# A change to a kernel

A Trainium2 kernel in Tile for eight cores. Each change is traced through the code before it is run; then its result is given, and at the end why.

## The inputs

From the reference program:

~~~python
kernel_name = 'mk_adj_preln_d4_adj_r2_ef943c'
~~~

The reference program's inputs, by name, type and shape, before any split over the cores:

~~~text
x: bfloat16 [8192, 64]
adj: bfloat16 [8192, 8192]
L0_gnn_u: bfloat16 [8192, 64]
L1_gnn_W: bfloat16 [128, 64]
L1_gnn_b: bfloat16 [64]
L2_gnn_W: bfloat16 [64, 64]
L3_gnn_W: bfloat16 [64, 128]
~~~

## The kernel

This version passes the check below.

~~~python
import concourse.tile as tile
from concourse import mybir
from concourse.masks import make_identity
F32 = mybir.dt.float32
BF16 = mybir.dt.bfloat16
ACT = mybir.ActivationFunctionType
ALU = mybir.AluOpType
NP = 4
LN_EPS = 1e-5
L2_EPS = 1e-12
KEEP_T = 0.1
GATHER = "R (g c) f -> S (R c) g f"
TINY = 1e-30
def input_shard_spec():
    rows = ("core_a", "core_b", "hbm")
    return {"x": (rows, None), "adj": (rows, None), "L0_gnn_u": (rows, None)}
def kernel(tc: tile.TileContext, ins: dict, outs: list) -> None:
    nc = tc.nc
    x_d, adj_d, u_d = ins["x"], ins["adj"], ins["L0_gnn_u"]
    w1_d, b1_d, w2_d, w3_d = ins["L1_gnn_W"], ins["L1_gnn_b"], ins["L2_gnn_W"], ins["L3_gnn_W"]
    out_d = outs[0]
    from contextlib import ExitStack
    with ExitStack() as st:
        cst = st.enter_context(tc.sbuf_pool(name="cst", bufs=1))
        big = st.enter_context(tc.sbuf_pool(name="big", bufs=1))
        wk = st.enter_context(tc.sbuf_pool(name="wk", bufs=2))
        st_stage = st.enter_context(ExitStack())
        stage = st_stage.enter_context(tc.sbuf_pool(name="stage", bufs=3))
        ps_t = st.enter_context(tc.psum_pool(name="ps_t", bufs=1))
        ps_y = st.enter_context(tc.psum_pool(name="ps_y", bufs=1))
        ps_z = st.enter_context(tc.psum_pool(name="ps_z", bufs=3))
        E = mybir.EngineType
        st.enter_context(tc.manual_schedule(engines={E.PE, E.DVE, E.Activation, E.SP, E.Pool}))
        xb = cst.tile([128, 2 * NP, 65], BF16, name="xb")
        ub = cst.tile([128, NP, 2, 64], BF16, name="ub")
        rows = "(p q s) f -> q p (s f)"
        nc.gpsimd.memset(xb[:, :, 64:65], 1.0)
        xb_v = xb[:].rearrange("q (p s) f -> q s p f", s=2)
        x_v = x_d[:, :].rearrange("(p q s) f -> q s p f", p=NP, s=2)
        for s in range(2):
            nc.scalar.dma_start(out=xb_v[:, s, :, 0:64], in_=x_v[:, s])
        nc.scalar.dma_start(out=ub[:].rearrange("q p s f -> q p (s f)"), in_=u_d[:, :].rearrange(rows, p=NP, s=2))
        T = [big.tile([128, 32, 256], F32, name=f"T{p}") for p in range(NP)]
        Tb = [t[:].bitcast(BF16).rearrange("k w (i e) -> k w i e", e=2) for t in T]
        h0_all = big.tile([128, 8, NP, 2, 65], BF16, name="h0_all")
        hA = [[big.tile([128, 8, 2, 64], BF16, name=f"hA{l}_{p}") for p in range(NP)] for l in range(3)]
        eps = cst.tile([128, 1], F32, name="eps")
        nc.gpsimd.memset(eps[:], LN_EPS)
        warm = cst.tile([128, 1], F32, name="warm")
        nc.scalar.sqrt(warm[:], eps[:])
        id32 = cst.tile([128, 128], F32, name="id32")
        make_identity(nc, id32[:])
        idb = cst.tile([128, 128], BF16, name="idb")
        nc.gpsimd.tensor_copy(idb[:], id32[:])
        shared = [h0_all[:]] + [t[:] for l in hA for t in l]
        st_cc = st.enter_context(ExitStack())
        cc = st_cc.enter_context(
            tc.collective(replica_groups=[list(range(8))], shared_outs=shared, sems=3 + 3 * NP)
        )
        sem_i = [0]
        def share(dst_tile, dst, src, pat, **sizes):
            s = cc.sems[sem_i[0]]
            sem_i[0] += 1
            inc = cc.remote_dma_broadcast_einops(dst, src, remote_sem=s, repeat=pat, sizes=sizes or None)
            cc.wait_inc(s, inc, acquire=[dst_tile])
        w1b = cst.tile([128, 64], BF16, name="w1b")
        w1a = cst.tile([65, 64], BF16, name="w1a")
        w2s = cst.tile([128, 64], BF16, name="w2s")
        w3n = cst.tile([64, 3, 64], BF16, name="w3n")
        w3b = cst.tile([128, 64], BF16, name="w3b")
        w3a = cst.tile([64, 64], BF16, name="w3a")
        w_loads = [(w1a[0:64, :], w1_d[0:64, :]), (w1a[64:65, :], b1_d[None, :]), (w3n[:, 0, :], w3_d[:, 0:64])]
        for hlf in range(2):
            w_loads.append((w1b[64 * hlf:64 * hlf + 64, :], w1_d[64:128, :]))
            w_loads.append((w2s[64 * hlf:64 * hlf + 64, :], w2_d[:, :]))
            w_loads.append((w3n[:, 1 + hlf, :], w3_d[:, 64:128]))
        adj_v = adj_d[:, :].rearrange("(p b i s) (k c) -> p s b k i c", p=NP, b=4, s=2, k=4)
        stages = {}
        def load(c):
            p, t, half = c // 4, (c // 2) % 2, c % 2
            sg = stages[c] = stage.tile([128, 2, 1024], F32, name="sg")
            if c >= 15:
                for bb in range(2):
                    for k in (0, 2):
                        nc.sync.dma_start(out=sg[32 * k:32 * k + 32, bb, :].bitcast(BF16), in_=adj_v[p, t, 2 * half + bb, k])
            else:
                for k in range(4):
                    nc.sync.dma_start(
                        out=sg[32 * k:32 * k + 32].bitcast(BF16),
                        in_=adj_v[p, t, 2 * half:2 * half + 2, k].rearrange("b i c -> i b c"),
                    )
            if c >= 2 and w_loads:
                dst, s = w_loads.pop(0)
                nc.sync.dma_start(out=dst, in_=s)
        def load_act(c):
            p, t, half = c // 4, (c // 2) % 2, c % 2
            if c >= 15:
                for bb in range(2):
                    for k in (1, 3):
                        nc.scalar.dma_start(out=stages[c][32 * k:32 * k + 32, bb, :].bitcast(BF16), in_=adj_v[p, t, 2 * half + bb, k])
        def tr(c, bb):
            p, t, half = c // 4, (c // 2) % 2, c % 2
            i0 = 128 * t + 32 * (2 * half + bb)
            src = stages[c][:, bb, :].rearrange("q (h w c) -> q w h c", h=2, w=32)
            n = 2 if (c, bb) == (15, 1) else 1
            for k in range(n):
                ws = slice(32 // n * k, 32 // n * (k + 1))
                nc.vector.transpose(T[p][:, ws, i0:i0 + 32], src[:, ws])
        def ln_stats(xs, n):
            bs = wk.tile([128, n, 6], F32, name=f"bs{n}")
            mv = wk.tile([128, n, 2], F32, name=f"mv{n}")
            for k in range(n):
                nc.vector.bn_stats(bs[:, k, :], xs[:, k, :])
            for k in range(n):
                nc.vector.bn_aggr(mv[:, k, :], bs[:, k, :])
            return mv
        def ln_sd(mv, n):
            sd = wk.tile([128, n], F32, name=f"sd{n}")
            nc.scalar.activation(sd[:], mv[:, :, 1], ACT.Sqrt, bias=eps[:, 0:1])
            return sd
        def ln_center(xs, mv, n):
            xm = wk.tile([128, n, 64], F32, name=f"xm{n}")
            nc.vector.tensor_tensor(xm[:], xs, mv[:, :, 0:1].broadcast_to([128, n, 64]), op=ALU.subtract)
            return xm
        def ln_scale(dst, xm, sd, n, scale=None):
            rs = wk.tile([128, n, 1], F32, name=f"rs{n}")
            nc.vector.reciprocal(rs[:, :, 0], sd[:])
            if scale is not None:
                nc.vector.tensor_tensor(rs[:, :, 0], rs[:, :, 0], scale, op=ALU.mult)
            nc.vector.scalar_tensor_tensor(dst, xm[:], 0.0, rs[:].broadcast_to([128, n, 64]), op0=ALU.max, op1=ALU.mult)
        keep = cst.tile([128, 8, 64], F32, name="keep")
        h0 = cst.tile([128, 8, 65], BF16, name="h0")
        nc.gpsimd.memset(h0[:, :, 64:65], 1.0)
        xs_all = cst.tile([128, 2 * NP, 65], F32, name="xs_all")
        xs = [xs_all[:, 2 * p:2 * p + 2, 0:64] for p in range(NP)]
        for c in range(3):
            load(c)
        xb8 = xb[:, :, 0:64]
        mv = ln_stats(xb8, 8)
        sd = ln_sd(mv, 8)
        nc.vector.tensor_scalar(keep[:], ub[:].rearrange("q p s f -> q (p s) f"), KEEP_T, 1.0 / (1.0 - KEEP_T), op0=ALU.is_ge, op1=ALU.mult)
        hx = xs_all[:, :, 0:64]
        nc.vector.tensor_tensor(hx, xb8, mv[:, :, 0:1].broadcast_to([128, 8, 64]), op=ALU.subtract)
        nc.vector.scalar_tensor_tensor(hx, hx, 0.0, keep[:], op0=ALU.max, op1=ALU.mult)
        rs = cst.tile([128, 8, 1], F32, name="rs0")
        nc.vector.reciprocal(rs[:, :, 0], sd[:])
        nc.vector.tensor_tensor(h0[:, :, 0:64], hx, rs[:].broadcast_to([128, 8, 64]), op=ALU.mult)
        share(h0_all[:], h0_all[:].rearrange("k g p e f -> k g (p e f)"), h0[:].rearrange("q k f -> q (k f)"), GATHER, g=8)
        degc = [cst.tile([128, 2], F32, name=f"degc{p}") for p in range(NP)]
        d1 = [xs_all[:, 2 * p:2 * p + 2, 64] for p in range(NP)]
        e2 = [cst.tile([128, 2], F32, name=f"e2{p}") for p in range(NP)]
        dinv = [cst.tile([128, 2], F32, name=f"dinv{p}") for p in range(NP)]
        rdeg = [cst.tile([128, 2], F32, name=f"rdeg{p}") for p in range(NP)]
        ho = [[cst.tile([128, 2, 64], BF16, name=f"ho{l}_{p}") for p in range(NP)] for l in range(3)]
        dh = {}
        sbd = [cst.tile([65, 2, 128], BF16, name=f"sbd{p}") for p in range(NP)]
        c3 = [keep[:, 2 * p:2 * p + 2, :] for p in range(NP)]
        yP = {}
        zP = {}
        v = {}
        def share_h(l, p):
            share(hA[l][p][:], hA[l][p][:].rearrange("k g e f -> k g (e f)"), ho[l][p][:].rearrange("q s f -> q (s f)"), GATHER, g=8)
        def share_tile(p, t):
            share(hA[0][p][:, :, t, :], hA[0][p][:, :, t, :], ho[0][p][:, t, :], GATHER, g=8)
        def y_tile(l, p):
            if (l, p) not in yP:
                yP[l, p] = ps_y.tile([128, 256], F32, name=f"y{p}", tag=f"y{p}")
            return yP[l, p]
        started = set()
        def mm_unit(l, jp, ip, last=False, mid=None, half=None, js=None):
            y = y_tile(l, ip)
            lo, hi = (0, 256) if half is None else (128 * half, 128 * half + 128)
            blocks = [(g, e) for g in range(8) for e in range(2) if js is None or e == js]
            for n, (g, e) in enumerate(blocks):
                if n == 6 and mid is not None:
                    mid()
                s = n % 2
                first = (l, ip, s) not in started
                started.add((l, ip, s))
                nc.tensor.matmul(
                    y[64 * s:64 * s + 64, lo:hi],
                    hA[l][jp][:, g, e, :],
                    Tb[ip][:, 8 * jp + g, lo:hi, e],
                    start=first,
                    stop=last and n + 2 >= len(blocks),
                    skip_group_check=True,
                )
        def self_unit(l, ip):
            y = y_tile(l, ip)
            for s in range(2):
                assert (l, ip, s) in started
                nc.tensor.matmul(
                    y[64 * s:64 * s + 64, 128 * s:128 * s + 128], ho[l][ip][:, s, :], idb[:],
                    start=False, stop=False, skip_group_check=True,
                )
        def z_self_t(sb, src, width):
            pt = ps_t.tile([128, 2, 128], BF16, name="ptz", tag="tr")
            for t in range(2):
                nc.tensor.transpose(pt[0:width, t, :], src[:, t, :], idb[:])
            nc.scalar.copy(sb[0:width], pt[0:width])
        def z_self_m(sb, z, w, width, start):
            for t in range(2):
                nc.tensor.matmul(z[:, t, :], sb[0:width, t, :], w[:], start=start and t == 0, stop=False, skip_group_check=True)
        def y_copy(l, p):
            ysb = v["ysb", p] = wk.tile([128, 256], BF16, name="ysb")
            y = y_tile(l, p)
            nc.scalar.copy(ysb[:], y[:])
        def z_mm(z, p, w, start):
            for t in range(2):
                nc.tensor.matmul(z[:, t, :], v["ysb", p][:, 128 * t:128 * t + 128], w[:], start=start and t == 0, stop=True, skip_group_check=True)
        pls = {}
        def l0_mm(p, t):
            if t == 0 or p >= 2:
                pls[p, t] = ps_z.tile([128, 2, 65], F32, name="pl", tag="z")
            else:
                pls[p, t] = pls[p, 0]
            pl = pls[p, t]
            nc.tensor.matmul(pl[:, t, :], idb[:], xb[:, 2 * p + t, :], start=t == 0 or p >= 2, stop=False, skip_group_check=True)
            for w in range(32):
                jp, g = divmod(w, 8)
                for e in range(2):
                    nc.tensor.matmul(
                        pl[:, t, :],
                        Tb[p][:, w, 128 * t:128 * t + 128, e],
                        h0_all[:, g, jp, e, :],
                        start=False,
                        stop=w == 31 and e == 1,
                        skip_group_check=True,
                    )
        def l0_b(p, t, n):
            k = 2 * p + t
            pl = pls[p, t][:, t:t + n, :]
            v["mv", p, t] = mv = ln_stats(pl[:, :, 0:64], n)
            v["sd", p, t] = ln_sd(mv, n)
            if p < 2:
                nc.scalar.copy(xs_all[:, k:k + n, :], pl)
                xm = v["xm", p, t] = wk.tile([128, n, 64], F32, name=f"xm{n}")
                nc.gpsimd.tensor_tensor(xm[:], xs_all[:, k:k + n, 0:64], mv[:, :, 0:1].broadcast_to([128, n, 64]), op=ALU.subtract)
            else:
                v["xm", p, t] = ln_center(pl[:, :, 0:64], mv, n)
                nc.scalar.copy(xs_all[:, k:k + n, :], pl)
        def l0_s(p, t, n):
            ln_scale(ho[0][p][:, t:t + n, :], v["xm", p, t], v["sd", p, t], n)
            if n == 2:
                share_h(0, p)
            else:
                share_tile(p, t)
        sqd = [cst.tile([128, 2], F32, name=f"sqd{p}") for p in range(NP)]
        pos = [cst.tile([128, 2], F32, name=f"pos{p}") for p in range(NP)]
        def l0_c(p):
            g = nc.gpsimd
            dh[p] = wk.tile([128, 2, 65], BF16, name="dh")
            g.tensor_scalar(degc[p][:], d1[p], 1.0, None, op0=ALU.max)
            g.tensor_copy(dh[p][:, :, 64], degc[p][:])
            g.tensor_scalar(sqd[p][:], d1[p], TINY, None, op0=ALU.max)
            ec = wk.tile([128, 2], F32, name="ec")
            g.tensor_scalar(ec[:], degc[p][:], L2_EPS, None, op0=ALU.mult)
            g.tensor_tensor(e2[p][:], ec[:], ec[:], op=ALU.mult)
            g.tensor_scalar(pos[p][:], d1[p], 0.0, None, op0=ALU.is_gt)
            for t in range(2):
                nc.scalar.activation(dh[p][:, t, 0:64], ho[0][p][:, t, :], ACT.Copy, scale=degc[p][:, t:t + 1])
            nc.scalar.sqrt(sqd[p][:], sqd[p][:])
        def l0_d(p):
            nc.vector.reciprocal(rdeg[p][:], d1[p])
            nc.vector.reciprocal(sqd[p][:], sqd[p][:])
            nc.vector.tensor_tensor(dinv[p][:], sqd[p][:], pos[p][:], op=ALU.mult)
        def l1_pre(p):
            l0_c(p)
            z_self_t(sbd[p], dh[p], 65)
        def l1_z0(p):
            z = zP[0, p] = ps_z.tile([128, 2, 64], F32, name="z1", tag="z")
            z_self_m(sbd[p], z, w1a, 65, True)
        def l1_z(p):
            z_mm(zP[0, p], p, w1b, False)
        def w3_prep():
            pt = ps_t.tile([128, 2, 128], BF16, name="pt", tag="tr")
            nc.tensor.transpose(pt[:, 0, 0:64], w3n[:, 1:3, :].rearrange("o h f -> o (h f)"), idb[0:64, 0:64])
            nc.tensor.transpose(pt[0:64, 1, 0:64], w3n[:, 0, :], idb[0:64, 0:64])
            nc.scalar.copy(w3b[:], pt[:, 0, 0:64])
            nc.scalar.copy(w3a[:], pt[0:64, 1, 0:64])
        plan = {}
        def at(c, bb, f, *a):
            plan.setdefault((c, bb), []).append(lambda: f(*a))
        for p in range(NP):
            c = 4 * p
            at(c + 1, 1, l0_mm, p, 0)
            at(c + 3, 1, l0_mm, p, 1)
            if p < 2:
                at(c + 4, 1, l0_b, p, 0, 2)
                at(c + 5, 0, l0_s, p, 0, 2)
                at(c + 6, 1, l1_pre, p)
            elif p == 2:
                at(c + 3, 0, l0_b, p, 0, 1)
                at(c + 3, 1, l0_s, p, 0, 1)
                at(c + 4, 1, l0_b, p, 1, 1)
                at(c + 5, 0, l0_s, p, 1, 1)
                at(c + 6, 1, l1_pre, p)
        u = lambda c, bb, jp, ip: at(c, bb, mm_unit, 0, jp, ip)
        u(6, 0, 0, 0), u(8, 0, 0, 1)
        u(10, 0, 1, 0), u(10, 1, 1, 1)
        at(12, 0, mm_unit, 0, 0, 2)
        at(12, 0, mm_unit, 0, 1, 2)
        for ip in range(3):
            at(12, 1, lambda ip=ip: mm_unit(0, 2, ip, js=0))
        at(13, 1, lambda: mm_unit(0, 0, 3, half=0))
        at(14, 0, lambda: mm_unit(0, 1, 3, half=0))
        at(14, 0, lambda: mm_unit(0, 2, 3, js=0, half=0))
        at(14, 1, lambda: mm_unit(0, 2, 0, js=1))
        at(15, 0, lambda: mm_unit(0, 2, 1, js=1))
        at(11, 0, w3_prep)
        for c in range(16):
            for bb in range(2):
                tr(c, bb)
                if bb == 1 and c + 3 < 16:
                    load(c + 3)
                for f in plan.get((c, bb), []):
                    f()
                if bb == 1 and c + 3 < 16:
                    load_act(c + 3)
        l0_b(3, 0, 1)
        l0_s(3, 0, 1)
        l0_b(3, 1, 1)
        l0_s(3, 1, 1)
        mm_unit(0, 2, 2, js=1)
        mm_unit(0, 2, 3, js=1, half=0)
        mm_unit(0, 0, 3, half=1)
        mm_unit(0, 1, 3, half=1)
        for p in range(3):
            self_unit(0, p)
        for p in range(3):
            l1_z0(p)
        mm_unit(0, 3, 0, js=0)
        for p in range(3):
            l0_d(p)
        l0_c(3)
        l0_d(3)
        st_stage.close()
        def l1_r(p):
            o = v["o", p] = wk.tile([128, 2, 64], F32, name="o1")
            for k in range(2):
                nc.scalar.activation(o[:, k, :], zP[0, p][:, k, :], ACT.Relu)
        def l1_a(p):
            z, o = zP[0, p], v["o", p]
            ss = v["ss", p] = wk.tile([128, 2], F32, name="ss")
            jk = wk.tile([128, 2, 64], F32, name="jk")
            for k in range(2):
                nc.vector.scalar_tensor_tensor(jk[:, k, :], z[:, k, :], 0.0, o[:, k, :], op0=ALU.max, op1=ALU.mult, accum_out=ss[:, k:k + 1])
            nc.vector.tensor_tensor(ss[:], ss[:], e2[p][:], op=ALU.max)
        def l1_q(p):
            ss = v["ss", p]
            nc.scalar.sqrt(ss[:], ss[:])
        def l1_b(p):
            o, ss = v["o", p], v["ss", p]
            nc.vector.reciprocal(ss[:], ss[:])
            for k in range(2):
                nc.vector.scalar_tensor_tensor(xs[p][:, k, :], o[:, k, :], ss[:, k:k + 1], xs[p][:, k, :], op0=ALU.mult, op1=ALU.add)
        def ln_a(p):
            v["mv", p] = mv = ln_stats(xs[p], 2)
            v["sd", p] = ln_sd(mv, 2)
        def ln_b(l, p, scale=None):
            if scale is None:
                xm = ln_center(xs[p], v["mv", p], 2)
            else:
                xm = wk.tile([128, 2, 64], F32, name="xm2")
                for k in range(2):
                    nc.vector.tensor_scalar(xm[:, k, :], xs[p][:, k, :], v["mv", p][:, k, 0:1], scale[:, k:k + 1], op0=ALU.subtract, op1=ALU.mult)
            ln_scale(ho[l][p][:], xm, v["sd", p], 2)
            share_h(l, p)
        def l1_n(p):
            ln_b(1, p, dinv[p][:])
        mm_unit(0, 3, 0, js=1, last=True)
        y_copy(0, 0)
        mm_unit(0, 3, 1, js=0, mid=lambda: l1_z(0))
        l1_r(0)
        mm_unit(0, 3, 1, js=1, last=True)
        l1_a(0)
        l1_q(0)
        y_copy(0, 1)
        l1_b(0)
        mm_unit(0, 3, 2, js=0)
        mm_unit(0, 3, 2, js=1, last=True, mid=lambda: l1_z(1))
        l1_r(1)
        y_copy(0, 2)
        ln_a(0)
        l1_n(0)
        mm_unit(0, 2, 3, half=1)
        self_unit(0, 3)
        z_self_t(sbd[3], dh[3], 65)
        mm_unit(0, 3, 3, last=True, mid=lambda: l1_z(2))
        l1_r(2)
        y_copy(0, 3)
        l1_a(1)
        l1_q(1)
        l1_z0(3)
        l1_z(3)
        l1_b(1)
        ln_a(1)
        for p in range(1, NP):
            if p < 3:
                if p == 1:
                    l1_r(3)
                l1_a(p + 1)
                l1_q(p + 1)
            l1_n(p)
            if p < 3:
                l1_b(p + 1)
                ln_a(p + 1)
        def l2_a(p):
            z = zP[1, p]
            for k in range(2):
                nc.vector.scalar_tensor_tensor(xs[p][:, k, :], z[:, 0, k, :], dinv[p][:, k:k + 1], xs[p][:, k, :], op0=ALU.mult, op1=ALU.add)
            ln_a(p)
            ln_b(2, p)
        def l2_c(p):
            v["sbz", p] = wk.tile([64, 2, 128], BF16, name="sbz")
            z_self_t(v["sbz", p], ho[2][p], 64)
        def l2_d(p):
            z = zP[1, p]
            z_self_m(v["sbz", p], z[:, 1], w3a, 64, False)
            nc.vector.tensor_tensor(c3[p], z[:, 1], xs[p][:], op=ALU.add)
        def l2_z(p):
            zP[1, p] = ps_z.tile([128, 2, 2, 64], F32, name="z2", tag="z")
            z_mm(zP[1, p][:, 0], p, w2s, True)
        for jp in range(2):
            for ip in range(NP):
                mm_unit(1, jp, ip)
        for ip in range(NP):
            mm_unit(1, 2, ip)
            if ip > 0:
                l2_z(ip - 1)
                l2_a(ip - 1)
            if ip > 1:
                l2_c(ip - 2)
            if ip > 2:
                l2_d(ip - 3)
            mm_unit(1, 3, ip, last=True)
            self_unit(1, ip)
            y_copy(1, ip)
        mm_unit(2, 0, 0)
        l2_z(3)
        l2_a(3)
        l2_c(2)
        l2_d(1)
        for ip in range(1, NP):
            mm_unit(2, 0, ip)
        st_cc.close()
        late = st.enter_context(tc.sbuf_pool(name="late", bufs=1))
        xg = [late.tile([64, 8, 2, 128], BF16, name=f"xg{p}") for p in range(NP)]
        cc = st.enter_context(tc.collective(replica_groups=[list(range(8))], shared_outs=[t[:] for t in xg], sems=NP))
        sem_i[0] = 0
        out_v = out_d[:, :].rearrange("(r p q a s) f -> p q r (a s f)", r=8, p=NP, a=2, s=2)
        def l3_z(p):
            zP[2, p] = ps_z.tile([128, 2, 64], F32, name="z3", tag="z")
            z_mm(zP[2, p], p, w3b, True)
        def l3_a(p):
            z = zP[2, p]
            xo = wk.tile([128, 2, 64], BF16, name="xo")
            for k in range(2):
                nc.vector.scalar_tensor_tensor(xo[:, k, :], z[:, k, :], rdeg[p][:, k:k + 1], c3[p][:, k, :], op0=ALU.mult, op1=ALU.add)
            share(xg[p][:], xg[p][:], xo[:].rearrange("q s f -> q (s f)"), "R (q a) f -> S q R a f", a=2)
            nc.sync.dma_start(out=out_v[p], in_=xg[p][:].rearrange("q r a f -> q r (a f)"))
        for ip in range(NP):
            mm_unit(2, 1, ip)
            if ip > 0:
                l3_z(ip - 1)
                l3_a(ip - 1)
            mm_unit(2, 2, ip)
            if ip == 0:
                l2_c(3)
                l2_d(2)
            if ip == 1:
                l2_d(3)
            mm_unit(2, 3, ip, last=True)
            y_copy(2, ip)
        l3_z(3)
        l3_a(3)
~~~

## The check

Each version is built for the chip and then run in the instruction-level simulator with its race detector on. The run must end, and the outputs must be finite and agree with the reference within bounds. A version can fail by a data race, a semaphore race, a deadlock, NaN or inf, wrong values, a read of memory that it has not written, or a refusal by the build. The simulator fills memory that was never written with NaN and refuses most reads of bytes that still belong to an earlier tile. Tile gives a tile its slot at its first write; tiles of one tag take their slots in the order in which the code first writes them, while other ready work may be reordered; a deadlock over slots is found when the kernel is built.

## Change 1, to the kernel above

~~~diff
--- before.py
+++ after.py
@@ -66,14 +66,14 @@
         w1b = cst.tile([128, 64], BF16, name="w1b")
         w1a = cst.tile([65, 64], BF16, name="w1a")
         w2s = cst.tile([128, 64], BF16, name="w2s")
-        w3n = cst.tile([64, 3, 64], BF16, name="w3n")
+        w3n = cst.tile([64, 4, 64], BF16, name="w3n")
         w3b = cst.tile([128, 64], BF16, name="w3b")
-        w3a = cst.tile([64, 64], BF16, name="w3a")
-        w_loads = [(w1a[0:64, :], w1_d[0:64, :]), (w1a[64:65, :], b1_d[None, :]), (w3n[:, 0, :], w3_d[:, 0:64])]
+        w3a = cst.tile([128, 64], BF16, name="w3a")
+        w_loads = [(w1a[0:64, :], w1_d[0:64, :]), (w1a[64:65, :], b1_d[None, :]), (w3n[:, 0, :], w3_d[:, 0:64]), (w3n[:, 1, :], w3_d[:, 0:64])]
         for hlf in range(2):
             w_loads.append((w1b[64 * hlf:64 * hlf + 64, :], w1_d[64:128, :]))
             w_loads.append((w2s[64 * hlf:64 * hlf + 64, :], w2_d[:, :]))
-            w_loads.append((w3n[:, 1 + hlf, :], w3_d[:, 64:128]))
+            w_loads.append((w3n[:, 2 + hlf, :], w3_d[:, 64:128]))
         adj_v = adj_d[:, :].rearrange("(p b i s) (k c) -> p s b k i c", p=NP, b=4, s=2, k=4)
         stages = {}
         def load(c):
@@ -162,23 +162,28 @@
             share(hA[l][p][:], hA[l][p][:].rearrange("k g e f -> k g (e f)"), ho[l][p][:].rearrange("q s f -> q (s f)"), GATHER, g=8)
         def share_tile(p, t):
             share(hA[0][p][:, :, t, :], hA[0][p][:, :, t, :], ho[0][p][:, t, :], GATHER, g=8)
-        def y_tile(l, p):
-            if (l, p) not in yP:
-                yP[l, p] = ps_y.tile([128, 256], F32, name=f"y{p}", tag=f"y{p}")
-            return yP[l, p]
+        def y_tile(l, p, half=None):
+            key = (l, p, half) if (l, p) == (2, 3) else (l, p)
+            if key not in yP:
+                tag = "y0" if key == (2, 3, 1) else f"y{p}"
+                yP[key] = ps_y.tile([128, 256], F32, name=f"y{p}", tag=tag)
+            return yP[key]
         started = set()
         def mm_unit(l, jp, ip, last=False, mid=None, half=None, js=None):
-            y = y_tile(l, ip)
+            y = y_tile(l, ip, half)
             lo, hi = (0, 256) if half is None else (128 * half, 128 * half + 128)
+            alone = (l, ip) == (2, 3)
+            dst = y[:, 0:128] if alone else y[:, lo:hi]
             blocks = [(g, e) for g in range(8) for e in range(2) if js is None or e == js]
             for n, (g, e) in enumerate(blocks):
                 if n == 6 and mid is not None:
                     mid()
                 s = n % 2
-                first = (l, ip, s) not in started
-                started.add((l, ip, s))
+                key = (l, ip, s, half if alone else None)
+                first = key not in started
+                started.add(key)
                 nc.tensor.matmul(
-                    y[64 * s:64 * s + 64, lo:hi],
+                    dst[64 * s:64 * s + 64, :],
                     hA[l][jp][:, g, e, :],
                     Tb[ip][:, 8 * jp + g, lo:hi, e],
                     start=first,
@@ -188,7 +193,7 @@
         def self_unit(l, ip):
             y = y_tile(l, ip)
             for s in range(2):
-                assert (l, ip, s) in started
+                assert (l, ip, s, None) in started
                 nc.tensor.matmul(
                     y[64 * s:64 * s + 64, 128 * s:128 * s + 128], ho[l][ip][:, s, :], idb[:],
                     start=False, stop=False, skip_group_check=True,
@@ -271,13 +276,15 @@
             z = zP[0, p] = ps_z.tile([128, 2, 64], F32, name="z1", tag="z")
             z_self_m(sbd[p], z, w1a, 65, True)
         def l1_z(p):
+            if p > 0:
+                l1_z0(p)
             z_mm(zP[0, p], p, w1b, False)
         def w3_prep():
             pt = ps_t.tile([128, 2, 128], BF16, name="pt", tag="tr")
-            nc.tensor.transpose(pt[:, 0, 0:64], w3n[:, 1:3, :].rearrange("o h f -> o (h f)"), idb[0:64, 0:64])
-            nc.tensor.transpose(pt[0:64, 1, 0:64], w3n[:, 0, :], idb[0:64, 0:64])
-            nc.scalar.copy(w3b[:], pt[:, 0, 0:64])
-            nc.scalar.copy(w3a[:], pt[0:64, 1, 0:64])
+            for k in range(2):
+                nc.tensor.transpose(pt[:, k, 0:64], w3n[:, 2 * k:2 * k + 2, :].rearrange("o h f -> o (h f)"), idb[0:64, 0:64])
+            nc.scalar.copy(w3a[:], pt[:, 0, 0:64])
+            nc.scalar.copy(w3b[:], pt[:, 1, 0:64])
         plan = {}
         def at(c, bb, f, *a):
             plan.setdefault((c, bb), []).append(lambda: f(*a))
@@ -327,8 +334,7 @@
         mm_unit(0, 1, 3, half=1)
         for p in range(3):
             self_unit(0, p)
-        for p in range(3):
-            l1_z0(p)
+        l1_z0(0)
         mm_unit(0, 3, 0, js=0)
         for p in range(3):
             l0_d(p)
@@ -391,7 +397,6 @@
         y_copy(0, 3)
         l1_a(1)
         l1_q(1)
-        l1_z0(3)
         l1_z(3)
         l1_b(1)
         ln_a(1)
@@ -412,12 +417,17 @@
             ln_a(p)
             ln_b(2, p)
         def l2_c(p):
-            v["sbz", p] = wk.tile([64, 2, 128], BF16, name="sbz")
-            z_self_t(v["sbz", p], ho[2][p], 64)
+            pt = ps_t.tile([128, 128], F32, name="pth", tag="tr")
+            for s in range(2):
+                nc.tensor.matmul(pt[64 * s:64 * s + 64, :], ho[2][p][:, s, :], idb[:], start=True, stop=True, skip_group_check=True)
+            v["sbh", p] = wk.tile([128, 128], BF16, name="sbh")
+            nc.scalar.copy(v["sbh", p][:], pt[:])
         def l2_d(p):
             z = zP[1, p]
-            z_self_m(v["sbz", p], z[:, 1], w3a, 64, False)
-            nc.vector.tensor_tensor(c3[p], z[:, 1], xs[p][:], op=ALU.add)
+            for s in range(2):
+                rows = slice(64 * s, 64 * s + 64)
+                nc.tensor.matmul(z[:, 1, s, :], v["sbh", p][rows, :], w3a[rows, :], start=False, stop=True, skip_group_check=True)
+            nc.vector.tensor_tensor(c3[p], z[:, 1], xs[p], op=ALU.add)
         def l2_z(p):
             zP[1, p] = ps_z.tile([128, 2, 2, 64], F32, name="z2", tag="z")
             z_mm(zP[1, p][:, 0], p, w2s, True)
@@ -429,48 +439,74 @@
             if ip > 0:
                 l2_z(ip - 1)
                 l2_a(ip - 1)
-            if ip > 1:
-                l2_c(ip - 2)
             if ip > 2:
                 l2_d(ip - 3)
             mm_unit(1, 3, ip, last=True)
             self_unit(1, ip)
             y_copy(1, ip)
+            if ip > 1:
+                l2_c(ip - 2)
         mm_unit(2, 0, 0)
         l2_z(3)
         l2_a(3)
+        l2_d(1)
+        mm_unit(2, 0, 1)
+        mm_unit(2, 0, 2)
         l2_c(2)
-        l2_d(1)
-        for ip in range(1, NP):
-            mm_unit(2, 0, ip)
         st_cc.close()
         late = st.enter_context(tc.sbuf_pool(name="late", bufs=1))
         xg = [late.tile([64, 8, 2, 128], BF16, name=f"xg{p}") for p in range(NP)]
-        cc = st.enter_context(tc.collective(replica_groups=[list(range(8))], shared_outs=[t[:] for t in xg], sems=NP))
+        cc = st.enter_context(tc.collective(replica_groups=[list(range(8))], shared_outs=[t[:] for t in xg], sems=NP + 1))
         sem_i[0] = 0
         out_v = out_d[:, :].rearrange("(r p q a s) f -> p q r (a s f)", r=8, p=NP, a=2, s=2)
         def l3_z(p):
             zP[2, p] = ps_z.tile([128, 2, 64], F32, name="z3", tag="z")
             z_mm(zP[2, p], p, w3b, True)
+        xo = {}
+        def l3_x(p, k, z):
+            nc.vector.scalar_tensor_tensor(xo[p][:, k, :], z, rdeg[p][:, k:k + 1], c3[p][:, k, :], op0=ALU.mult, op1=ALU.add)
+        def l3_store(p):
+            nc.sync.dma_start(out=out_v[p], in_=xg[p][:].rearrange("q r a f -> q r (a f)"))
         def l3_a(p):
-            z = zP[2, p]
-            xo = wk.tile([128, 2, 64], BF16, name="xo")
+            xo[p] = wk.tile([128, 2, 64], BF16, name="xo")
             for k in range(2):
-                nc.vector.scalar_tensor_tensor(xo[:, k, :], z[:, k, :], rdeg[p][:, k:k + 1], c3[p][:, k, :], op0=ALU.mult, op1=ALU.add)
-            share(xg[p][:], xg[p][:], xo[:].rearrange("q s f -> q (s f)"), "R (q a) f -> S q R a f", a=2)
-            nc.sync.dma_start(out=out_v[p], in_=xg[p][:].rearrange("q r a f -> q r (a f)"))
-        for ip in range(NP):
-            mm_unit(2, 1, ip)
-            if ip > 0:
-                l3_z(ip - 1)
-                l3_a(ip - 1)
+                l3_x(p, k, zP[2, p][:, k, :])
+            share(xg[p][:], xg[p][:], xo[p][:].rearrange("q s f -> q (s f)"), "R (q a) f -> S q R a f", a=2)
+            l3_store(p)
+        def tail_c(k):
+            ysb = v["ysb", 3, k] = wk.tile([128, 128], BF16, name="ysbh")
+            nc.scalar.copy(ysb[:], y_tile(2, 3, k)[:, 0:128])
+        def tail_z(k):
+            z = ps_z.tile([128, 64], F32, name="zt", tag="z")
+            nc.tensor.matmul(z[:], v["ysb", 3, k][:], w3b[:], start=True, stop=True, skip_group_check=True)
+            l3_x(3, k, z[:])
+            part = xg[3][:, :, :, 64 * k:64 * k + 64]
+            share(part, part, xo[3][:, k, :], "R (q a) f -> S q R a f", a=2)
+        mm_unit(2, 1, 0)
+        l2_c(3)
+        mm_unit(2, 1, 1)
+        l2_d(2)
+        l2_d(3)
+        mm_unit(2, 2, 0)
+        mm_unit(2, 3, 0, last=True)
+        y_copy(2, 0)
+        for ip in range(1, 3):
+            if ip == 2:
+                mm_unit(2, 1, 2)
             mm_unit(2, 2, ip)
-            if ip == 0:
-                l2_c(3)
-                l2_d(2)
-            if ip == 1:
-                l2_d(3)
+            l3_z(ip - 1)
+            l3_a(ip - 1)
             mm_unit(2, 3, ip, last=True)
             y_copy(2, ip)
-        l3_z(3)
-        l3_a(3)
+        xo[3] = wk.tile([128, 2, 64], BF16, name="xo")
+        for half in range(2):
+            for jp in range(NP):
+                mm_unit(2, jp, 3, half=half, last=jp == 3)
+                if (half, jp) == (0, 1):
+                    l3_z(2)
+                    l3_a(2)
+                if (half, jp) == (1, 0):
+                    tail_z(0)
+            tail_c(half)
+        tail_z(1)
+        l3_store(3)
~~~

### Trace

1. Hunks in order.
 - `w3n` grows to [64,4,64], `w3a` to [128,64]; `w_loads` gains one entry and the index becomes `2 + hlf`.
 - `y_tile`/`mm_unit`: layer 2, tile 3 is split into two PSUM tiles, tags `y3` and `y0`, and the `started` keys get a fourth field.
 - `self_unit`: the assert uses the new key.
 - `l1_z0` for p=1..3 moves into `l1_z`; tag `z` order is concerned.
 - `w3_prep`: two full 64x128 transposes.
 - `l2_c`/`l2_d`: new `pth` (tag `tr`), `sbh` (two buffers), and two matmuls on partition halves.
 - Layer 2/3 order is rearranged; collective semaphores become NP+1; `tail_c`, `tail_z`, `ysbh`, `zt` and split shares of `xg[3]` are added.

2. Weight loads. The list has 4+6=10 entries; `load(c)` pops one for each c from 2 to 15, so 14 chances. The last entry, `w3n[:, 3, :]`, goes at `load(11)`, which the loop calls at c=8, bb=1. `w3_prep` runs at (11,0), so all four planes are written first. Transpose k=0 takes planes 0 and 1, both W3[:,0:64], and yields two stacked copies for `w3a`. k=1 yields the same for `w3b` from planes 2 and 3. Both outputs are [128,64]. Closed.

3. `y_tile` keys. For any tile but (2,3) the key is `(l,p)` and `dst = y[:, lo:hi]`, as before. For (2,3) with half=0 the tag is `y3`; the earlier user (1,3) is last read by `y_copy(1, 3)`, which comes earlier. With half=1 the tag is `y0`; `y_copy(2, 0)` has been issued before. Destination `y[:, 0:128]` matches the 128 columns of `Tb[ip][..., lo:hi, e]`. `y_copy` is never called for (2,3). The start flag appears once per (half, s). s=0 and s=1 outputs lie in different quadrants, so neither clear reaches the other. The assert key `(l, ip, s, None)` is what `mm_unit` adds for layers 0 and 1. Closed.

4. Tag `z`, three slots a, b, c. Tiles in first-write order: pl0 a, pl1 b, pl(2,0) c, pl(2,1) a, pl(3,0) b, pl(3,1) c, z1_0 a, z1_1 b, z1_2 c, z1_3 a, z2_0 b, z2_1 c, z2_2 a, z2_3 b, z3_0 c, z3_1 a, z3_2 b, zt0 c, zt1 a. Does any wait on a later reader? z1_3 needs `l1_r(0)`, `l1_a(0)`: earlier. z2_3 needs `l2_d(0)`, issued at ip=3 of layer 1, before `l2_z(3)`. z3_0 needs `l2_d(1)`; z3_1 and z3_2 need `l2_d(2)`, `l2_d(3)`, issued before `mm_unit(2, 2, 0)`. zt0 and zt1 need `l3_a(0)` and `l3_a(1)`. All earlier, so no slot cycle.

5. z1 accumulation. `z_self_m(..., True)` starts on t=0 and clears the bank; t=1 then overwrites on clear bits; `z_mm(..., False)` adds. For p > 0 `l1_z0(p)` now directly precedes `z_mm`. `sbd[3]` is filled by `z_self_t(sbd[3], dh[3], 65)` before `l1_z(3)`. Closed.

6. `l2_c`. `nc.tensor.matmul(pt[64 * s:64 * s + 64, :], ho[2][p][:, s, :], idb[:], start=True...)` gives pt[64s+f, q] = ho[q,s,f]. K is 128, M is 64: two column tiles, disjoint quadrants, one bank. The Trainium skill's PSUM page permits different column tiles to share a bank at disjoint partitions. 128 fp32 columns are 512 bytes, inside the bank. `sbh` has two slots: sbh2 reuses sbh0's, read by `l2_d(0)` earlier; sbh3 reuses sbh1's, read by `l2_d(1)` earlier. Each `ho[2][p]` is written by `l2_a(p)` before its `l2_c(p)`. Closed.

7. `l2_d`. The lines are `rows = slice(64 * s, 64 * s + 64)` and `nc.tensor.matmul(z[:, 1, s, :], v["sbh", p][rows, :], w3a[rows, :], start=False, ...)`. Arithmetic: out[q,o] = sum over f of ho[q,s,f]·W3[o,f], which is right. Bits: `l2_z` started the bank and set only columns 0..127; columns 128..255 are clear, so `start=False` overwrites. Values in program order are right.

8. Is the pair ordered on the array? For s=0 the operands start at partition 0 with K=64, so the matmul occupies rows 0..63. For s=1 they start at partition 64, so rows 64..127. These are two row tiles. Both outputs span all 128 partitions of one tile, `z2`, which is 2·2·64·4 = 1024 bytes in one bank: columns 128..191 and 192..255, the same four quadrants. The Trainium skill's PSUM page states that different row tiles may not access one bank at the same time, that software must synchronise them, and that two such writes of one tiling mode into one bank and quadrant raise the collision error from four fp32 columns per matmul. Here each writes 64.

9. Does anything stand between them? The loop body is one matmul, so s=1 follows s=0 directly on the PE queue; only a weight load to the other rows lies between, and the tensor engine page says such a load is pulled ahead and the matmuls then overlap, starting about 4 ns apart. Tile's tracking gives two PE instructions queue order only, which is not enough across row tiles. Different columns do not help, since collisions go by bank and quadrant. The old form did not have this: `z_self_m(v["sbz", p], z[:, 1], w3a, 64, False)` kept both matmuls on rows 0..63. It happens four times, first in `l2_d(0)`.

10. Other matmul pairs. `mm_unit`, `self_unit`, `z_mm`, `l2_c` and `tail_z` have K=128; `z_self_m` keeps rows from 0. No other new row tile appears.

11. Tail. Semaphores: `l3_a` for p=0,1,2 uses three, `tail_z` two: five, equal to NP+1. `part` is [64,8,2,64]; source [128,64] with a=2 gives q=64; half k is columns 64k..64k+63, matching the (s f) order of `out_v`. `l3_store(3)` follows both shares. `tail_z(k)` contracts 128 partitions against the doubled `w3b`, as `z_mm` does for t=k. `xo` has two slots; `xo[3]` is first written after `l3_a(2)`, and reuses the slot of `xo[1]`. `ysbh` has one tile per half. Closed.

12. Weighing. Values, slots, semaphores and shapes hold. The one fault met is the pair in `l2_d`: two row tiles writing one PSUM bank and the same quadrants with nothing ordering them. The operands make this so on every schedule; what remains open is whether the simulator's detector counts the pair. The forecast is a data race in the form of a PSUM bank conflict.

Verdict before the run: it fails with a data race (chance of passing: 30 in 100).

### Result

The version failed with a data race.

~~~text
concourse.bass_interp.WorkerRaceCondition: Worker process crashed during simulation: 1 (exit code 1), 2 (exit code 1), 3 (exit code 1), 4 (exit code 1), 5 (exit code 1), 6 (exit code 1), 7 (exit code 1), 8 (exit code 1)
Worker 1 raised bass_rust.PsumBankConflict: PSUM bank conflict (core 0): PE WRITE(z2_1691) and the earlier PE WRITE(z2_1691) both use PSUM bank 7, partitions 0-31, and nothing orders them: the earlier instruction is PE instruction #2226 and engine PE is only synchronized with PE instructions through #2188. PSUM collision: two Tensor Engine matmuls from different row tiles (stationary operands at SBUF partitions 0 and 64, tiling mode 64x128) write the same PSUM bank quadrant (partitions 0-127 and 0-127) without ordering. The PE array runs different row tiles of one tiling mode concurrently; on  [cut]
Prior Instruction I-1828 :  PE Matmult out=[dt.float32@z2_1691_set+128:[[256, 128], [1, 64]]] in=[dt.bfloat16@w3a_159_set:[[64, 64], [1, 64]], dt.bfloat16@sbh_1790_set:[[128, 64], [1, 128]]] start_tensor_calc=False stop_tensor_calc=True tile_size=(64, 128) tile_position=(0, 0) ldweights=False  layer=timed_kernel
Current Instruction I-1829 :  PE Matmult out=[dt.float32@z2_1691_set+192:[[256, 128], [1, 64]]] in=[dt.bfloat16@w3a_159_set+4096:[[64, 64], [1, 64]], dt.bfloat16@sbh_1790_set+8192:[[128, 64], [1, 128]]] start_tensor_calc=False stop_tensor_calc=True tile_size=(64, 128) tile_position=(64, 0) ldweights=False  update:S[PE_88]+=2 layer=timed_kernel
Prior Instruction Traceback:
File "kernel.py", line 443, in kernel
l2_d(ip - 3)
File "kernel.py", line 429, in l2_d
nc.tensor.matmul(z[:, 1, s, :], v["sbh", p][rows, :], w3a[rows, :], start=False, stop=True, skip_group_check=True)
~~~

## Trying a fix

Step 8 found the pair and step 9 the missing order: the message's I-1828 and I-1829 are `l2_d`'s matmuls from partitions 0 and 64 into `z2`, bank 7. Reading each half on the vector engine before the next matmul writes supplies the order without another bank.

~~~diff
--- before.py
+++ after.py
@@ -428,5 +428,5 @@
                 rows = slice(64 * s, 64 * s + 64)
                 nc.tensor.matmul(z[:, 1, s, :], v["sbh", p][rows, :], w3a[rows, :], start=False, stop=True, skip_group_check=True)
-            nc.vector.tensor_tensor(c3[p], z[:, 1], xs[p], op=ALU.add)
+                nc.vector.tensor_tensor(c3[p][:, s, :], z[:, 1, s, :], xs[p][:, s, :], op=ALU.add)
         def l2_z(p):
             zP[1, p] = ps_z.tile([128, 2, 2, 64], F32, name="z2", tag="z")
~~~

The add for s=0 waits for its matmul, and the matmul for s=1 waits for that add, since Tile serialises two engines on one bank even at disjoint columns. Values and space stay the same. No cycle arises, because earlier vector work needs only earlier matmuls. The remaining risks are that the bank dependency misses disjoint columns, or that the split shares of `xg[3]`, which the first fault hid, fail. Chance of passing: 83 in 100.

The patched version passed the check.

The run confirms that the vector engine's read between the two matmuls is order enough for the detector, and that no second fault was hidden; the patched version was not run on a chip. The patch cures the fault. It gives up the overlap of the two row tiles and the single add per tile, while `l2_c` stays as changed. A tile of tag `tr`, in another bank, could have taken one half instead.

## Why change 1 failed

The rule is on the Trainium skill's PSUM page: matmuls of different row tiles of one tiling mode must not write one bank and quadrant unordered, and disjoint columns do not help. Before the change `z_self_m` kept both products on one row tile, where queue order is enough. The fault is expected on a chip too: the page measured error 1004 for such writes at four or more fp32 columns per matmul (this kernel not run on one).

The trace in hindsight. Steps 8 and 9 decided it. The run settled the doubt left in step 12, whether the detector counts the pair. Step 10 holds: the new matmuls in `tail_z` and `l2_c` both have K=128, so neither adds a row tile. Recounted, and in agreement: 10 weight loads against 14 chances, five semaphores for NP+1, 1024 bytes for `z2`. The slot, bit and tail findings of steps 4, 5 and 11 fit the pass of the patched version, which keeps those lines.

To carry over. When a matmul is split over partition halves of its operands, check whether the resulting row tiles write the same PSUM bank and quadrant; disjoint columns and PE queue order do not make that safe.
